# A change to a kernel

A Trainium2 kernel in raw Bass. Each change is traced through the code before it is run; then its result is given, and at the end why.

## The inputs

From the reference program:

~~~python
kernel_name = 'mk_seq_preln_d1_jaxref_r4_335a24'
~~~

The reference program's inputs, by name, type and shape:

~~~text
L0_attn_x: float32 [8, 1024, 256]
L0_attn_ln_g: float32 [256]
L0_attn_ln_b: float32 [256]
L0_attn_W_in: float32 [1024, 256]
L0_attn_conv_w: float32 [512, 4]
L0_attn_conv_b: float32 [512]
L0_attn_W_xp: float32 [48, 512]
L0_attn_W_dt: float32 [512, 16]
L0_attn_b_dt: float32 [512]
L0_attn_A_log: float32 [512, 16]
L0_attn_D: float32 [512]
L0_attn_W_out: float32 [256, 512]
L0_ffn_router_w: float32 [256, 8]
L0_ffn_router_b: float32 [8]
L0_ffn_we_gate: float32 [8, 256, 256]
L0_ffn_we_up: float32 [8, 256, 256]
L0_ffn_we_down: float32 [8, 256, 256]
~~~

## The kernel

This version passes the check below. Parts that the changes do not touch are left out, as marked.

~~~python
from contextlib import ExitStack
import numpy as np
import concourse.bass as bass
from concourse import mybir
F32 = mybir.dt.float32
U32 = mybir.dt.uint32
ALU = mybir.AluOpType
ACT = mybir.ActivationFunctionType
AX_X = mybir.AxisListType.X
P = 128
BATCH, SEQ, DM = 8, 1024, 256
DI, NS, TAPS, RANK = 512, 16, 4, 16
NE = 8
T = 512
NQ = BATCH * SEQ // T
QT = T // P
DC = DM // P
CC = DI // P
R = 4
G = NS // R
J = P // 32
UN = CC * G
EPS = 1e-5
CAP = NQ * T + P
ZERO_PAGE = NE * CAP
ROWS = ZERO_PAGE + P
RW = DM + 2
NOWHERE = 4.0 * NQ * T
LAST = 3 * NE - 2
NTH = 16
FIRST = -UN - 7
SCATTER = 8
LG, PL, WT = 2, 13, 3
NX, NY = 7, 2
# ... lines 35 to 40 stand in the diff
        self.ready = UN * (q + 1)
        self.nk = LAST if q == NQ - 1 else 2 * QT if q > 0 else 1
        self.tiles = before.tiles + before.nk if before else 0
        rows = [(k, t) for k in range(2) for t in range(QT)]
        a_slot = 2 if q >= NQ - 2 else 2
        self.scatter = {row: self.ready + SCATTER + n // a_slot for n, row in enumerate(rows)}
        self.swap = self.scatter[0, QT - 1]
        if q == NQ - 1:
            first = max(self.ready + TAIL_AT, before.at[-1] + 1)
            self.at = [first + k for k in range(self.nk)]
        elif q == NQ - 2:
# ... lines 52 to 89 left out
         3): ["D2"], (-1, 4): ["E2"], (0, 4): ["L2"], (1, 3): ["D3", "E3"], (2, 2): ["L3"], (17, 2): ["O0"],
         (18, 1): ["O1"], (20, 2): ["F0"], (20, 3): ["F1"], (21, 3): ["R0"], (24, 0): ["K0"]}
def listed(table, first, s, place):
    return [(q, k) for q in range(NQ) for k in (table if q > 0 else first).get((s - UN * q, place), [])]
def pieces(s, at, first):
# ... lines 95 to 100 stand in the diff
    return listed(TAKES, TAKES0, s, place)
TURNED, DOWN = [], []
for s in range(FIRST, TOTAL_SLOTS):
    for _ in tiles_in(s - 3, False):
        DOWN.append((s, len(TURNED)))
    for _ in tiles_in(s, False):
        TURNED.append((s, len(DOWN)))
RESULTS_BEFORE = [sum(d[0] < s for d in DOWN) for s, _ in TURNED]
TOKENS_BEFORE = [n for _, n in DOWN]
TOKENS_WITH = [sum(t[0] <= s for t in TURNED) for s, _ in DOWN]
LATE = len(TURNED)
RING = [item for s in range(FIRST, TOTAL_SLOTS) for place in range(5) for item in made_in(s, place)]
MADE = {item: k + 1 for k, item in enumerate(RING)}
TAKEN = {item: k + 1 for k, item in enumerate(RING)}
FIVE = sum(q == 0 and name[0] in "XUWPZ" or name == "D0" and q == 0 for q, name in RING)
# ... lines 116 to 124 left out
def mamba_moe(nc, x, w_in, w_xp, w_dt, w_out, w_moe, chan, a_log, ln_gb, r_w, r_b, consts, out):
    with ExitStack() as ctx:
        def sb(name, shape, dt=F32):
            return ctx.enter_context(nc.sbuf_tensor(name, shape, dt))
        def ps(name, shape):
            return ctx.enter_context(nc.psum_tensor(name, shape, F32))
        def sem(name):
            return ctx.enter_context(nc.semaphore(name))
# ... lines 133 to 140 left out
        d_conv = lies(2048, CC, TAPS, P)
# ... lines 142 to 147 left out
        REPS = 9222
        rep_all = lies(REPS, 2, 2, J * T)
        rep_dt = rep_all[:, :, 0].rearrange("p b (j t) -> p b j t", t=T)
        rep_dtu = rep_all[:, :, 1].rearrange("p b (j t) -> p b j t", t=T)
        hs = lies(REPS + 4 * J * T, 3, J, T)
        w_xp_s = sb("w_xp_s", [P, CC, RANK + 2 * NS])
        w_out_s = sb("w_out_s", [P, CC, DM])
        chan_s = sb("chan_s", [P, CC, TAPS + 3])
        a_s = sb("a_s", [P, UN, J])
# ... lines 157 to 162 left out
        before = const_s[:, P + 32:2 * P + 32]
        ones = const_s[:, 2 * P + 32 + NE:2 * P + 33 + NE].to_broadcast([P, P])
# ... lines 165 to 177 left out
        d_skip = sb("d_skip", [P, CC, P])
# ... lines 179 to 185 left out
        rst = sb("rst", [P, 2, QT, 13])
        halo = sb("halo", [P, CC, TAPS - 1])
        uc = sb("uc", [P, 2, CC, T])
        sz = sb("sz", [P, 2, CC, T])
        t_s = sb("t_s", [P, T])
# ... lines 191 to 196 stand in the diff
        ix = sb("ix", [P, QT, 8], U32)
        gap = sb("gap", [P, QT, 2])
        wv = sb("wv", [P, 2, QT])
        hot = sb("hot", [P, 2, QT, NE])
        r5 = sb("r5", [P, QT + 2, NE])
# ... lines 202 to 225 left out
        dA = ps("dA", [P, J, T])
# ... lines 227 to 230 left out
        bc_d = nc.dram_tensor("bc_d", (2 * NS, T), F32, kind="Internal").ap()
        dt_d = nc.dram_tensor("dt_d", (2, 2, CC, P, T), F32, kind="Internal").ap()
        sorted_x = nc.dram_tensor("sorted_x", (ROWS, RW), F32, kind="Internal").ap()
        s_w = sem("s_w")
        s_w2 = sem("s_w2")
        s_init = sem("s_init")
        s_diag = sem("s_diag")
        s_a = sem("s_a")
# ... lines 239 to 260 left out
        s_dtw = [sem(f"s_dtw{i}") for i in range(2)]
        s_b = [sem(f"s_brow{g}") for g in range(G)]
        s_c = [sem(f"s_crow{g}") for g in range(G)]
        s_rdt = [sem(f"s_rdt{i}") for i in range(2)]
        s_rdtu = [sem(f"s_rdtu{i}") for i in range(2)]
        s_exp = sem("s_exp")
# ... lines 267 to 277 stand in the diff
        s_x2w = sem("s_x2w")
        s_xf = sem("s_xf")
        s_lg = sem("s_lg")
        s_gap = sem("s_gap")
        s_ge = sem("s_ge")
# ... lines 283 to 286 left out
        s_past = sem("s_past")
        s_te = sem("s_te")
        s_sct = [[sem(f"s_sct{k}{i}") for i in range(2)] for k in range(2)]
        s_swap = sem("s_swap")
        s_xt = [sem(f"s_xt{i}") for i in range(NX)]
# ... lines 292 to 298 stand in the diff
        s_tg = sem("s_tg")
        s_td = sem("s_td")
        s_xv = sem("s_xv")
        s_yv = sem("s_yv")
        s_tanh = sem("s_tanh")
# ... lines 304 to 315 left out
        def wait(eng, s, value):
            if value > 0:
                eng.wait_ge(s, value)
# ... lines 319 to 328 left out
        def bank(q, name):
            k = BANK[q, name]
            return dA[:, k - 1, :] if k > 0 else ring[:, :]
        block = ctx.enter_context(nc.Block())
        @block.sync
        def _(sp):
            sp.dma_start(xs[:, 0], x_v[0]).then_inc(s_x[0], 16)
            skip = 2 * P + 32
            for dst, src in ((const_s[:, 0:skip], consts[:, 0:skip]), (const_s[:, skip:], consts[:, skip + P:]), (ln_s[:], ln_gb),
                             (chan_s[:], chan), (w_in_s[:], w_in)):
                sp.dma_start(dst, src).then_inc(s_w, 16)
            for dst, src in ((w_xp_s, w_xp), (w_dt_s, w_dt), (a_s, a_log), (w_out_s, w_out), (rw_s, r_w), (rb_s, r_b)):
                sp.dma_start(dst[:], src).then_inc(s_w2, 16)
# ... lines 342 to 346 left out
            def store_bc(q):
                wait(sp, s_ract, TAKEN[q, "P0"])
                for g in range(G):
                    wait(sp, s_b[g], 64 * q)
                    wait(sp, s_c[g], 64 * q)
                sp.dma_start(bc_d, xd[RANK:RANK + 2 * NS, :]).then_inc(s_bcw, 16)
            def load_b(q, g):
                wait(sp, s_bcw, 16 * q + 16)
                wait(sp, s_dbu, UN * q - G + g + 1)
                for r in range(R):
                    src = bc_d[R * g + r:R * g + r + 1, :].to_broadcast([32, T])
                    sp.dma_start(b_bc[32 * r:32 * r + 32, g, :], src).then_inc(s_b[g], 16)
# ... lines 359 to 374 stand in the diff
            def load_rep(q, c, part):
                used = G * (CC * q + c - 1)
                sp.wait_ge(s_dtw[c % 2], 32 * (2 * q + c // 2 + 1))
                wait(sp, s_exp, J * used)
# ... lines 379 to 386 stand in the diff
            def tile_row(eng, g, k):
                return eng.value_load(tb[0:1, g.b, k:k + 1], min_val=0, max_val=ZERO_PAGE)
            def load_tile(g, k):
                v = g.tiles + k
                if k == 0:
# ... lines 392 to 413 left out
            def no_tokens(e):
                sp.wait_ge(s_none, 2)
                if e < NE:
                    sp.wait_ge(s_pad, 1)
                    at = sp.value_load(te_pad[0:1, e:e + 1], min_val=0, max_val=ZERO_PAGE - T - P)
                    dst, n = sorted_x[bass.ds(at, T + P), :].rearrange("(k p) d -> p k d", p=P), (T + P) // P
                else:
                    dst, n = sorted_x[ZERO_PAGE:ROWS, :].rearrange("(k p) d -> p k d", p=P), 1
                sp.dma_start(dst, nothing.unsqueeze(1).to_broadcast([P, n, RW])).then_inc(s_zero, 16)
            def load_late(e):
                if e < 4:
                    sp.wait_ge(s_ring, max(MADE_ALL[NQ - 1, kind] for kind in "ZW"))
                elif e < 6:
                    sp.wait_ge(s_ring, MADE_ALL[NQ - 1, "D"])
                    sp.wait_ge(s_bcw, 16 * NQ)
                    for i in range(2):
                        sp.wait_ge(s_dtw[i], 64 * NQ)
                else:
# ... lines 432 to 438 stand in the diff
                front = 0 <= q + 1 < NQ
                for p, k in pieces(s, (-4, -1, 1, 6), (-10, -1, 3, 6)):
                    store_dt(p, k)
                if q >= 0 and front and n == 7 or s == -13:
                    store_bc(q + 1)
# ... lines 444 to 450 left out
                    load_tile(g, k)
                if q >= 0 and front and n >= 12:
                    load_b(q + 1, n - 12)
                if s == -12:
                    for g in range(G):
# ... lines 456 to 461 stand in the diff
                    load_rep(q + 1, 0, (0, 1))
                if 0 <= q < NQ and n - 1 in (0, 4, 8):
                    load_rep(q, (n - 1) // G + 1, (2, 3))
                if q >= 0 and front and n - 1 == 12 or s == -9:
                    load_rep(q + 1, 0, (2, 3))
                if n == 0 and 0 <= q < NQ:
                    load_c(q, G - 1)
                if front and n >= 13:
# ... lines 470 to 473 left out
                    for e, at in enumerate((11, 11, 12, 12, 13, 13, 14, 14, 15)):
                        if n == at:
                            no_tokens(e)
            sp.wait_ge(s_add, 16 * TILES)
            sp.wait_ge(s_x2w, 16 * NQ)
# ... lines 479 to 485 stand in the diff
                    last = pe.transpose(bank(q, f"X{c}")[:, i * P:(i + 1) * P], xn[:, i, c * P:(c + 1) * P], ident)
                last.then_inc(s_ring, 1)
            def in_proj(q, ch):
                name = f"U{ch}" if ch < CC else f"Z{ch - CC}"
                pe.wait_ge(s_ract, TAKEN_ALL[q, "X"])
# ... lines 491 to 500 left out
            def x_proj(q):
# ... lines 502 to 504 left out
                for c in range(CC):
                    last = pe.matmul(bank(q, "P0")[0:RANK + 2 * NS, :], w_xp_s[:, c, :], uc[:, q % 2, c, :], start=c == 0, stop=c == CC - 1)
# ... lines 507 to 510 left out
            def out_proj(q, a):
                pe.wait_ge(s_yg, CC * (q + 1))
                pe.wait_ge(s_xs, q + 1)
                for i in range(2 * a, 2 * a + 2):
                    for c in range(CC):
# ... lines 516 to 524 left out
            def router(q):
                pe.wait_ge(s_ract, TAKEN_ALL[q, "F"])
                pe.matmul(ring[:, 0:QT * NE].rearrange("p (i e) -> p i e", e=NE), const_s[0:1, 2 * P + 32 + NE:2 * P + 33 + NE].to_broadcast([1, P]),
                          rb_s[0:1, :].unsqueeze(1).to_broadcast([1, QT, NE]), start=True, stop=False, skip_group_check=True)
# ... lines 529 to 533 left out
            def ranks(q):
# ... lines 535 to 539 left out
                pe.matmul(rows[:, 0:n + 1], ident, r5[:, n:n + 1, :].to_broadcast([P, n + 1, NE]), start=True, stop=False, skip_group_check=True)
                pe.matmul(rows[:, n + 1:n + 2], ident, r5[:, n + 1:n + 2, :], start=False, stop=False, skip_group_check=True)
                for k in range(2):
                    pe.matmul(rows[:, 0:n], before, hot[:, k, 0:n, :], start=False, stop=False, skip_group_check=True)
                    for i in range(n):
                        later = n + 1 - i
                        last = pe.matmul(rows[:, i + 1:n + 2], ones, hot[:, k, i:i + 1, :].to_broadcast([P, later, NE]),
                                         start=False, stop=k == 1 and i == n - 1, skip_group_check=True)
                last.then_inc(s_ring, 1)
            def make(item):
# ... lines 550 to 557 left out
                if kind == "Z":
                    in_proj(q, CC + c)
# ... lines 560 to 567 left out
                if kind == "F":
                    transpose_xf(q, c)
                if kind == "R":
                    router(q)
                if kind == "K":
                    ranks(q)
# ... lines 574 to 586 stand in the diff
                last.then_inc(s_ymm, 1)
            def down(g, k):
                v = g.tiles + k
                pe.wait_ge(s_h, v + 1)
                pe.wait_ge(s_wdn[v % 2], by_parity(v))
                wait(pe, s_yv, v)
# ... lines 593 to 611 left out
                    for c in range(DC):
                        col = c * 2 * DM + f * P
                        last = pe.matmul(p_g[:, f, :], w_e[:, v % 2, col:col + P], xT[:, v % 2, c, :], start=c == 0, stop=c == DC - 1)
                last.then_inc(s_tg, 1)
            def late_transpose(g, k):
# ... lines 617 to 624 stand in the diff
                last.then_inc(s_ta, 1)
            expert = {}
            def late_gate_up(g, k):
                v = g.tiles + k
                pe.wait_ge(s_te, g.q + 1)
                e = expert[v] = pe.value_load(te[0:1, g.b, k:k + 1], min_val=0, max_val=NE - 1)
                pe.wait_ge(s_xv, v + 1)
                if v == LATE:
                    pe.wait_ge(s_yg, CC * NQ)
# ... lines 634 to 639 left out
            def late_turn(g, k):
# ... lines 641 to 643 left out
                for c in range(DC):
                    last = pe.transpose(dA[:, v % 2, c * P:(c + 1) * P], hT[:, v % 2, c, :], ident)
# ... lines 646 to 655 left out
            for s in range(FIRST, TOTAL_SLOTS):
# ... lines 657 to 664 left out
                if 0 < s <= UN * NQ:
                    weigh(s - 1)
# ... lines 667 to 677 left out
                    make(item)
                for item in made_in(s, 3):
                    make(item)
                for item in made_in(s, 4):
                    make(item)
# ... lines 683 to 695 stand in the diff
                act.activation(d_skip[:, c, :], ident, ACT.Copy, scale=chan_s[:, c, TAPS + 2:TAPS + 3]).then_inc(s_diag, 1)
            def totals(q):
                act.wait_ge(s_x[q % 3], 16 * (q // 3 + 1))
                wait(act, s_mean[0], q)
                for i in range(QT):
                    last = act.activation(xs[:, q % 3, i, :], xs[:, q % 3, i, :], ACT.Copy, accum_out=total[:, 0, i:i + 1])
                last.then_inc(s_tot, 1)
            def free(k, q):
# ... lines 704 to 708 left out
                elif q >= 2:
# ... lines 710 to 720 left out
            def norm_x(q):
                act.wait_ge(s_rs[0], q + 1)
                for i in range(QT):
                    last = act.activation(xn[:, i, :], xs[:, q % 3, i, :], ACT.Identity, scale=rst[:, 0, i, 5:6], bias=rst[:, 0, i, 7:8])
                last.then_inc(s_xn, 1)
                act.wait_ge(s_xn, q + 1)
                for i in range(QT):
                    last = act.activation(xs[:, q % 3, i, :], xs[:, q % 3, i, :], ACT.Identity, scale=rst[:, 0, i, 8:9], bias=rst[:, 0, i, 9:10])
                last.then_inc(s_xs, 1)
            def norm_x2(q):
                act.wait_ge(s_rs[1], q + 1)
                for i in range(QT):
                    last = act.activation(xf[:, q % 2, i, 0:DM], xs[:, q % 3, i, :], ACT.Identity, scale=rst[:, 1, i, 1:2], bias=rst[:, 1, i, 3:4])
                last.then_inc(s_xf, 1)
                act.wait_ge(s_tables, 5)
                act.activation(xf[:, q % 2, :, DM + 1].bitcast(U32), token[:, QT * q:QT * q + QT], ACT.Copy).then_inc(s_token, 1)
            def take_u(q, c):
                v = CC * q + c
                if v >= 2:
                    act.wait_ge(s_ring, MADE[(v - 2) // CC, f"W{(v - 2) % CC}"])
                head = zero3[:] if q % 2 == 0 else halo[:, c, :]
                act.activation(ubuf[:, c % 2, 0:TAPS - 1], head, ACT.Copy).then_inc(s_halo, 1)
                act.wait_ge(s_halo, v + 1)
                if q % 2 == 0:
                    act.activation(halo[:, c, :], bank(q, f"U{c}")[:, T - TAPS + 1:T], ACT.Copy)
                act.activation(ubuf[:, c % 2, TAPS - 1:], bank(q, f"U{c}"), ACT.Copy).then_inc(s_ract, 1)
            def take_conv(q, c):
                wait(act, s_yg, CC * (q - 2) + c + 1)
                act.activation(uc[:, q % 2, c, :], bank(q, f"W{c}"), ACT.Identity, bias=chan_s[:, c, TAPS:TAPS + 1]).then_inc(s_ract, 1)
            def take_z(q, c):
                if q >= 2:
                    act.wait_ge(s_ring, MADE_ALL[q - 2, "O"])
                act.activation(sz[:, q % 2, c, :], bank(q, f"Z{c}"), ACT.Copy).then_inc(s_ract, 1)
            def take_xd(q):
                wait(act, s_bcw, 16 * q)
                n = RANK + 2 * NS
                act.activation(xd[0:n, :], bank(q, "P0")[0:n, :], ACT.Copy).then_inc(s_ract, 1)
            def take_dt(q, c):
                wait(act, s_dtw[c % 2], 32 * (2 * q + c // 2))
                act.activation(dtub[:, c % 2, :], bank(q, f"D{c}"), ACT.Abs, bias=chan_s[:, c, TAPS + 1:TAPS + 2])
                act.activation(dtb[:, c % 2, :], bank(q, f"D{c}"), ACT.Relu, bias=chan_s[:, c, TAPS + 1:TAPS + 2]).then_inc(s_ract, 1)
            def exp_abs(q, c):
                v = CC * q + c
                act.wait_ge(s_ract, TAKEN[q, f"D{c}"])
                act.activation(dtub[:, c % 2, :], dtub[:, c % 2, :], ACT.Exp, scale=-1.0).then_inc(s_e, 1)
# ... lines 766 to 769 left out
                act.activation(t_s[:], t_s[:], ACT.Identity, bias=1.0, scale=-1.0).then_inc(s_s, 1)
            def log_one(q, c):
                act.wait_ge(s_t, CC * q + c + 1)
# ... lines 773 to 779 left out
            def take(item):
# ... lines 781 to 791 left out
                if kind == "X":
                    if q >= 1:
                        act.wait_ge(s_ring, MADE_ALL[q - 1, "Z"])
                    act.activation(xnT[:, c, :], bank(*item), ACT.Identity,
                                   scale=ln_s[:, 0, c:c + 1], bias=ln_s[:, 1, c:c + 1]).then_inc(s_ract, 1)
# ... lines 797 to 806 left out
                if kind == "O":
                    wait(act, s_mean[1], q)
                    for i in range(2):
                        last = act.activation(xs[:, q % 3, 2 * c + i, :], ring[:, i * DM:i * DM + DM], ACT.Copy,
                                              accum_out=total[:, 1, 2 * c + i:2 * c + i + 1])
                    last.then_inc(s_ract, 1)
                if kind == "F":
                    if q + 2 < NQ:
                        act.wait_ge(s_ring, MADE_ALL[q + 2, "X"])
                    act.activation(xfT[:, c, :], ring[:], ACT.Copy).then_inc(s_ract, 1)
                if kind == "R":
                    wait(act, s_lg, LG * q)
                    act.activation(lg[:], ring[:, 0:QT * NE].rearrange("p (i e) -> p i e", e=NE), ACT.Copy).then_inc(s_ract, 1)
                if kind == "K":
                    wait(act, s_state, q)
                    act.activation(r5[:], ring[:, 0:(QT + 2) * NE].rearrange("p (i e) -> p i e", e=NE), ACT.Copy).then_inc(s_ract, 1)
            def decay(u, j):
                q, n = u // UN, u % UN
                c = n // G
# ... lines 826 to 849 stand in the diff
            def second_weight(q):
                act.wait_ge(s_w12, WT * (q + 1))
                scattered_all(act, 0, q)
                act.activation(xf[:, q % 2, :, DM], wv[:, 1], ACT.Copy).then_inc(s_swap, 1)
            def take_xt(g, k):
# ... lines 855 to 857 left out
                src = dA[:, 2 + v % 2, 0:DM] if v >= LATE else p_a[:, 0:DM]
                act.activation(xT[:, v % 2], src.rearrange("p (c t) -> p c t", t=P), ACT.Copy).then_inc(s_xv, 1)
            def take_y(g, k):
# ... lines 861 to 865 left out
                act.activation(yt[:, v % NY, :], p_a[:, DM:2 * DM], ACT.Copy, scale=xt[:, v % NX, DM:DM + 1]).then_inc(s_yv, 1)
            def late_take(g, k):
# ... lines 868 to 870 left out
                act.activation(hT2[:, v % 2], dA[:, v % 2, 0:DM].rearrange("p (c t) -> p c t", t=P), ACT.Copy).then_inc(s_th, 1)
            def tanh(g, k):
# ... lines 873 to 875 left out
                act.activation(th[:, v % 2], gate(g, v), ACT.Tanh, scale=0.5).then_inc(s_tanh, 1)
            diagonals(0)
            for s in range(FIRST, TOTAL_SLOTS):
# ... lines 879 to 888 left out
                for p in ahead(s, 9, -19):
                    totals(p)
                if 0 <= s < UN * NQ and q % 2 == 0:
                    keep01(s)
                if n == 3 and 0 <= q - 1 < NQ:
# ... lines 894 to 899 stand in the diff
                    squares(0, p)
                if 0 <= s + 1 < UN * NQ:
                    decay(s + 1, 1)
                for item in taken_in(s, 1):
                    take(item)
                for item in taken_in(s, 2):
                    take(item)
# ... lines 907 to 928 stand in the diff
                    norm_x2(q - 1)
                if s in (FIRST + 3, FIRST + 4, FIRST + 5):
                    diagonals(s - FIRST - 2)
                if s == FIRST + 6:
                    decay_rates()
        @block.vector
        def _(dve):
            def tables():
                dve.wait_ge(s_w, 80)
                dve.tensor_reduce(lane[:, 0:1], before, AX_X, ALU.add).then_inc(s_tables, 1)
                dve.tensor_scalar(r5[:, QT, :], iota, float(CAP), None, ALU.mult).then_inc(s_tables, 1)
                dve.tensor_scalar(r5[:, QT + 1, :], iota, 0.0, None, ALU.mult).then_inc(s_tables, 1)
                dve.wait_ge(s_tables, 1)
                dve.tensor_scalar(lane[:, 1:2], lane[:, 0:1], -1.0, float(P - 1), ALU.mult, ALU.add).then_inc(s_tables, 1)
# ... lines 943 to 976 stand in the diff
                dve.tensor_tensor(sz[:, q % 2, c, :], yps[:], sz[:, q % 2, c, :], ALU.mult).then_inc(s_yg, 1)
            def route(q):
                count = [LG * q]
                def then(ins):
                    ins.then_inc(s_lg, 1)
                    count[0] += 1
                    dve.wait_ge(s_lg, count[0])
# ... lines 984 to 992 left out
                dve.tensor_tensor(hot[:], ix[:, :, 0:2].rearrange("p i k -> p k i").unsqueeze(3).to_broadcast([P, 2, QT, NE]),
                                  iota.unsqueeze(1).unsqueeze(1).to_broadcast([P, 2, QT, NE]), ALU.is_equal).then_inc(s_hot, 1)
            def weights(q):
                count = [WT * q]
                def then(ins):
                    ins.then_inc(s_w12, 1)
                    count[0] += 1
                    dve.wait_ge(s_w12, count[0])
# ... lines 1001 to 1003 left out
                then(dve.tensor_scalar(wv[:, 0], e, 1.0, 2.0, ALU.add, ALU.mult))
                then(dve.reciprocal(w0, wv[:, 0]))
                then(dve.tensor_tensor(wv[:, 1], w0, e, ALU.mult))
            def place(q):
                done = [PL * q]
                def step_of(ins):
                    ins.then_inc(s_place, 1)
                    done[0] += 1
                    return done[0]
# ... lines 1013 to 1019 stand in the diff
                                              rows_k[:, 0 if last else 1:NTH - 1 if last else NTH].unsqueeze(1).to_broadcast([P, NE, NTH - 1]),
                                              ALU.is_gt if last else ALU.is_ge))
                if q == NQ - 2:
                    dve.tensor_copy(te_pad[:], r5[:, QT, :]).then_inc(s_pad, 1)
                dve.wait_ge(s_place, a)
                a2 = step_of(dve.tensor_reduce(posf[:], row2[:], AX_X, ALU.add))
                dve.wait_ge(s_place, b)
                c = step_of(dve.tensor_reduce(count_e[:, 1:NE + 1], full[:, :, 1:NTH], AX_X, ALU.add))
# ... lines 1028 to 1031 left out
                e = step_of(dve.tensor_tensor_scan(upto[:], ones_e.to_broadcast([P, NE + 1]), count_e[:], 0.0, ALU.mult, ALU.add))
                dve.wait_ge(s_place, e)
                f = step_of(dve.tensor_tensor(past[:, 0:nk, 0:NE + 1], upto[:].unsqueeze(1).to_broadcast([P, nk, NE + 1]),
                                              iota_k[:, 0:nk].unsqueeze(2).to_broadcast([P, nk, NE + 1]), ALU.is_le))
                g5 = step_of(dve.scalar_tensor_tensor(base[:, 1:NE + 1], upto[:, 0:NE], -float(P), head[:], ALU.mult, ALU.add))
# ... lines 1037 to 1040 left out
                dve.tensor_reduce(tef[:, 0:nk], past[:, 0:nk, 1:NE], AX_X, ALU.add).then_inc(s_past, 1)
# ... lines 1042 to 1045 left out
                k = step_of(dve.tensor_tensor(past[:, 0:nk], past[:, 0:nk], step[:].unsqueeze(1).to_broadcast([P, nk, NE + 2]), ALU.mult))
                dve.wait_ge(s_place, j)
                dve.scalar_tensor_tensor(r5[:, QT + 1, :], taken[:], -float(P), r5[:, QT + 1, :], ALU.mult, ALU.add).then_inc(s_state, 1)
                dve.tensor_copy(te[:, g.b, 0:nk], tef[:, 0:nk])
                dve.wait_ge(s_place, k)
                m = step_of(dve.tensor_reduce(tbf[:, 0:nk], past[:, 0:nk], AX_X, ALU.add))
# ... lines 1052 to 1054 left out
            def activate(g, k):
                v = g.tiles + k
                dve.wait_ge(s_tanh, v + 1)
                dve.scalar_tensor_tensor(th[:, v % 2], th[:, v % 2], 1.0, gate(g, v), ALU.add, ALU.mult).then_inc(s_ga, 1)
# ... lines 1059 to 1061 left out
                else:
                    dve.wait_ge(s_turn, v - LATE - 1)
                dve.tensor_tensor(hT[:, v % 2], th[:, v % 2], up(g, v), ALU.mult).then_inc(s_h, 1)
            for s in range(FIRST, TOTAL_SLOTS):
                q, n = s // UN, s % UN
                unit = 0 <= s < UN * NQ
# ... lines 1068 to 1075 stand in the diff
                        place(p)
                if unit:
# ... lines 1078 to 1084 stand in the diff
                if tail and n == 0:
                    gated(q - 1, CC - 1)
                if n == 6 and tail:
# ... lines 1088 to 1093 stand in the diff
            pool.memset(base[:, NE + 1:NE + 2], float(ZERO_PAGE)).then_inc(s_init, 1)
            pool.memset(step[:, NE + 1:NE + 2], 1.0).then_inc(s_init, 1)
            pool.memset(count_e[:, 0:1], 0.0).then_inc(s_init, 1)
            pool.memset(xd[:], 0.0).then_inc(s_init, 1)
            pool.memset(nhalf[:], -0.5).then_inc(s_init, 1)
            pool.memset(eps[:], EPS).then_inc(s_init, 1)
            pool.memset(one[:], 1.0).then_inc(s_init, 1)
# ... lines 1101 to 1107 stand in the diff
                    return rst[:, k, :, i]
                def then(dst, a, b, op):
                    pool.tensor_tensor(dst, a, b, op).then_inc(s_pow[k], 1)
                    count[0] += 1
                    pool.wait_ge(s_pow[k], count[0])
                pool.wait_ge(s_sq[k], q + 1)
                wait(pool, s_xs if k == 0 else s_xf, q)
                then(col(12), square[:, k], share[:], ALU.mult)
                then(col(0), col(12), eps[:], ALU.add)
                then(col(1), col(0), nhalf[:], ALU.pow)
                if k == 1:
                    pool.tensor_tensor(col(3), col(11), col(1), ALU.mult).then_inc(s_rs[k], 1)
                    return
                then(col(9), col(11), col(1), ALU.mult)
                then(col(8), col(1), one[:], ALU.add)
                then(col(4), col(1), col(1), ALU.mult)
                then(col(6), col(4), col(12), ALU.mult)
                then(col(10), col(6), eps[:], ALU.add)
                then(col(3), col(10), nhalf[:], ALU.pow)
                pool.tensor_tensor(col(5), col(1), col(3), ALU.mult)
                pool.tensor_tensor(col(7), col(9), col(3), ALU.mult).then_inc(s_rs[k], 1)
            def mean(k, q):
# ... lines 1130 to 1134 left out
                pool.tensor_tensor(rst[:, k, :, 11], total[:, k], mshare[:], ALU.mult).then_inc(s_mean[k], 1)
            def drive(u):
                q, n = u // UN, u % UN
                c, g = n // G, n % G
                pool.wait_ge(s_rdtu[c % 2], 64 * (2 * q + c // 2 + 1))
                pool.wait_ge(s_b[g], 64 * (q + 1))
                wait(pool, s_ymm, u - 2)
                pool.tensor_tensor(hs[:, u % 3], rep_dtu[:, c % 2], b_bc[:, g, :].unsqueeze(1).to_broadcast([P, J, T]), ALU.mult).then_inc(s_dbu, 1)
# ... lines 1143 to 1152 stand in the diff
            def less_lost(q, c):
                v = CC * q + c
                pool.wait_ge(s_l, v + 1)
                pool.wait_ge(s_t, v + 1)
                pool.tensor_tensor(dtub[:, c % 2, :], dtub[:, c % 2, :], t_s[:], ALU.add).then_inc(s_sub, 1)
            def plus_relu(q, c):
                v = CC * q + c
                pool.wait_ge(s_sub, v + 1)
                pool.tensor_tensor(dtb[:, c % 2, :], dtb[:, c % 2, :], dtub[:, c % 2, :], ALU.add).then_inc(s_sp, 1)
            def dtu(q, c):
                pool.wait_ge(s_sp, CC * q + c + 1)
                pool.wait_ge(s_uc, q + 1)
                pool.tensor_tensor(dtub[:, c % 2, :], dtb[:, c % 2, :], uc[:, q % 2, c, :], ALU.mult).then_inc(s_dt, 1)
# ... lines 1166 to 1175 left out
            def add_rows(g, k):
# ... lines 1177 to 1181 left out
                pool.indirect_dma_start(out=out_rows, out_offset=bass.IndirectOffsetOnAxis(ap=number, axis=0), in_=yt[:, v % NY, :], in_offset=None,
                                        bounds_check=NQ * T - 1, oob_is_err=False, compute_op=ALU.add).then_inc(s_add, 16)
            def no_token():
                pool.wait_ge(s_ring, MADE_ALL[NQ - 2, "O"])
                pool.memset(nothing, 0.0).then_inc(s_none, 1)
                pool.wait_ge(s_none, 1)
                pool.memset(nothing[:, DM + 1:DM + 2].bitcast(U32), int(NOWHERE)).then_inc(s_none, 1)
            for s in range(FIRST, TOTAL_SLOTS):
# ... lines 1190 to 1195 stand in the diff
                    add_rows(g, k)
                for g, k in tiles_in(s - 5, True):
                    add_rows(g, k)
                for p, k, t in scattered(s):
# ... lines 1200 to 1207 stand in the diff
                    no_token()
                for p, k in pieces(s, (-8, -3, 0, 2), (-11, -1, 1, 2)):
                    less_lost(p, k)
                if n == 2 and 0 <= q - 1 < NQ:
                    mean(1, q - 1)
                for p, k in pieces(s, (-7, -2, 0, 4), (-11, -1, 1, 4)):
                    plus_relu(p, k)
                for p, k in pieces(s, (-9, -4, -1, 1), (-12, -3, 0, 1)):
                    round_off(p, k)
                for p, k in pieces(s, (-6, -2, 0, 4), (-11, -1, 1, 4)):
                    dtu(p, k)
def program(nc, args):
    mamba_moe(nc, *args)
def kernel(**inputs):
    import concourse.bacc as bacc
    from concourse.bass_utils import run_bass_kernel_spmd
    i = {k[3:]: np.asarray(v) for k, v in inputs.items()}
    def rows(a, k):
        return a.reshape(k, P, -1).transpose(1, 0, 2)
# ... lines 1227 to 1230 left out
    chan = np.concatenate([rows(i["attn_conv_w"], CC)] + [cols(i[n], CC)[:, :, None] for n in
                          ("attn_conv_b", "attn_b_dt", "attn_D")], axis=2)
    a_log = i["attn_A_log"].reshape(CC, J, 32, G, R).transpose(4, 2, 0, 3, 1).reshape(P, UN, J)
# ... lines 1234 to 1241 left out
    arrays = {
        "x": i["attn_x"],
        "w_in": rows(i["attn_W_in"].T, DC),
        "w_xp": rows(i["attn_W_xp"].T, CC),
        "w_dt": w_dt,
        "w_out": rows(i["attn_W_out"].T, CC),
# ... lines 1248 to 1265 left out
~~~

## The check

Each version is built for the chip and then run in the instruction-level simulator with its race detector on. The run must end, and the outputs must be finite and agree with the reference within bounds. A version can fail by a data race, a semaphore race, a deadlock, NaN or inf, wrong values, a read of memory that it has not written, or a refusal by the build. The simulator fills memory that was never written with NaN and refuses most reads of bytes that still belong to an earlier tile.

## Change 1, to the kernel above

~~~diff
--- before.py
+++ after.py
@@ -35,6 +35,15 @@
 LATE_FROM = UN * NQ + 1
 TILE_AT = [17, 20, 22, 24, 26, 28, 29, 31]
 TAIL_AT = 9
+NEVER = 1.0e30
+SLOWEST = -1.0e-26
+POOLED = (1, 4, 7, 10, 13)
+def pooled(u):
+    return u % UN in POOLED
+def pooled_to(u):
+    return sum(pooled(v) for v in range(u + 1))
+def kept_to(u):
+    return u + 1 - pooled_to(u)
 class Batch:
     def __init__(self, q, before):
         self.q, self.b = q, q % 3
@@ -95,6 +104,8 @@
     return [(q, c) for q in range(NQ) for c in range(CC) if s == UN * q + (at if q > 0 else first)[c]]
 def ahead(s, n, second):
     return [q for q in range(NQ) if s == (second if q == 1 else UN * (q - 2) + n)]
+def firsts(s):
+    return [(s // UN, s % UN // G)] if 0 <= s < UN * NQ and s // UN % 2 == 1 and s % G == 0 else []
 def made_in(s, place):
     return listed(MAKES, MAKES0, s, place)
 def taken_in(s, place):
@@ -191,6 +202,8 @@
         b_bc = sb("b_bc", [P, G, T])
         c_bc = sb("c_bc", [P, G, T])
         carry = sb("carry", [P, UN, J])
+        dt0 = sb("dt0", [P, 2, J, 2])
+        e0 = sb("e0", [P, G, J])
         xf = sb("xf", [P, 2, QT, RW])
         lg = sb("lg", [P, QT, NE])
         mx = sb("mx", [P, QT, 8])
@@ -267,11 +280,16 @@
         s_dbu = sem("s_dbu")
         s_scan = sem("s_scan")
         s_carry01 = sem("s_carry01")
-        s_carry2 = sem("s_carry2")
+        s_carry23 = sem("s_carry23")
+        s_m23 = sem("s_m23")
+        s_h23 = sem("s_h23")
+        s_rate = sem("s_rate")
+        s_dt0 = [sem(f"s_dt0{i}") for i in range(2)]
+        s_first = sem("s_first")
+        s_e0 = sem("s_e0")
+        s_w0 = sem("s_w0")
+        s_inject = sem("s_inject")
         s_m01 = sem("s_m01")
-        s_m2 = sem("s_m2")
-        s_h3 = sem("s_h3")
-        s_carry3 = sem("s_carry3")
         s_hp = sem("s_hp")
         s_ymm = sem("s_ymm")
         s_yg = sem("s_yg")
@@ -292,7 +310,6 @@
         s_wall = sem("s_wall")
         s_turn = sem("s_turn")
         s_th = sem("s_th")
-        s_last = sem("s_last")
         s_wgu = [sem(f"s_wgu{i}") for i in range(2)]
         s_wdn = [sem(f"s_wdn{i}") for i in range(2)]
         s_ta = sem("s_ta")
@@ -359,16 +376,17 @@
             def load_c(q, g):
                 used = UN * q - G + g + 1
                 wait(sp, s_bcw, 16 * q + 16)
-                wait(sp, s_m2, used)
-                wait(sp, s_hp, used)
-                if q % 2 == 1:
-                    sp.wait_ge(s_last, UN * (q // 2) + UN - G + g + 1)
+                wait(sp, s_m01, used)
+                wait(sp, s_m23, kept_to(used - 1))
+                wait(sp, s_hp, pooled_to(used - 1))
                 for r in range(R):
                     src = bc_d[NS + R * g + r:NS + R * g + r + 1, :].to_broadcast([32, T])
                     sp.dma_start(c_bc[32 * r:32 * r + 32, g, :], src).then_inc(s_c[g], 16)
             def store_dt(q, c):
                 wait(sp, s_rdt[c % 2], 64 * (2 * (q - 2) + c // 2 + 1))
                 wait(sp, s_rdtu[c % 2], 64 * (2 * (q - 2) + c // 2 + 1))
+                if q % 2 == 1:
+                    wait(sp, s_dt0[c % 2], 64 * (2 * (q // 2 - 1) + c // 2 + 1))
                 sp.wait_ge(s_dt, CC * q + c + 1)
                 for k, src in enumerate((dtb, dtub)):
                     sp.dma_start(dt_d[q % 2, k, c], src[:, c % 2, :]).then_inc(s_dtw[c % 2], 16)
@@ -379,8 +397,15 @@
                 wait(sp, s_dbu, used)
                 for k, (dst, s) in enumerate(((rep_dt, s_rdt), (rep_dtu, s_rdtu))):
                     src = dt_d[q % 2, k, c].rearrange("(j d) t -> d j t", j=J)
+                    skip = 1 if k == 0 else 0
                     for r in part:
-                        sp.dma_start(dst[32 * r:32 * r + 32, c % 2], src).then_inc(s[c % 2], 16)
+                        sp.dma_start(dst[32 * r:32 * r + 32, c % 2, :, skip:], src[:, :, skip:]).then_inc(s[c % 2], 16)
+            def load_first(q, c):
+                sp.wait_ge(s_dtw[c % 2], 32 * (2 * q + c // 2 + 1))
+                wait(sp, s_first, CC * (q // 2) + c - 1)
+                src = dt_d[q % 2, 0, c].rearrange("(j d) t -> d j t", j=J)
+                for r in range(R):
+                    sp.dma_start(dt0[32 * r:32 * r + 32, c % 2], src[:, :, 0:2]).then_inc(s_dt0[c % 2], 16)
             def store_x2(q):
                 wait(sp, s_ract, TAKEN_ALL[q, "O"])
                 sp.dma_start(out_v[q], xs[:, q % 3]).then_inc(s_x2w, 16)
@@ -432,7 +457,7 @@
                     sp.wait_ge(s_exp, J * (UN * NQ - G))
                     sp.wait_ge(s_dbu, UN * NQ - G)
                 sp.dma_start(arena[:, 6 * DM * e:6 * DM * (e + 1)], w_moe[e]).then_inc(s_wall, 16)
-            sp.wait_ge(s_init, 11)
+            sp.wait_ge(s_init, 12)
             sp.wait_ge(s_w2, 96)
             for s in range(FIRST, TOTAL_SLOTS):
                 q, n = s // UN, s % UN
@@ -456,6 +481,10 @@
                         load_b(0, g)
                 if q == NQ - 1 and n in (4, 5, 6, 7, 9, 10, 13, 14):
                     load_late((4, 5, 6, 7, 9, 10, 13, 14).index(n))
+                if 0 <= q < NQ and q % 2 == 1 and n in (0, 4, 8):
+                    load_first(q, n // G + 1)
+                if q >= 0 and front and q % 2 == 0 and n == 12:
+                    load_first(q + 1, 0)
                 if 0 <= q < NQ and n in (0, 4, 8):
                     load_rep(q, n // G + 1, (0, 1))
                 if q >= 0 and front and n == 12 or s == -9:
@@ -479,7 +508,7 @@
         @block.tensor
         def _(pe):
             pe.wait_ge(s_w, 80)
-            pe.wait_ge(s_init, 11)
+            pe.wait_ge(s_init, 12)
             def transpose_x(q, c):
                 pe.wait_ge(s_xn, q + 1)
                 for i in range(QT):
@@ -574,13 +603,14 @@
             def weigh(u):
                 q, n = u // UN, u % UN
                 c, g = n // G, n % G
-                if q % 2 == 0:
-                    pe.wait_ge(s_last, UN * (q // 2) + n + 1)
                 if g == 0:
                     wait(pe, s_yg, CC * q + c)
                     pe.matmul(yps[:], d_skip[:, c, :], uc[:, q % 2, c, :], start=True, stop=False, skip_group_check=True)
-                pe.wait_ge(s_m2, u + 1)
-                pe.wait_ge(s_hp, u + 1)
+                pe.wait_ge(s_m01, u + 1)
+                if pooled(u):
+                    pe.wait_ge(s_hp, pooled_to(u))
+                else:
+                    pe.wait_ge(s_m23, kept_to(u))
                 for j in range(J):
                     last = pe.matmul(yps[32 * j:32 * j + 32, :], sumsel, hs[:, u % 3, j, :],
                                      start=False, stop=g == G - 1, skip_group_check=True)
@@ -617,8 +647,9 @@
                 v = g.tiles + k
                 pe.wait_ge(s_xt[v % NX], 16 * (v // NX + 1))
                 if v == LATE:
-                    pe.wait_ge(s_m2, UN * NQ)
-                    pe.wait_ge(s_h3, UN * NQ)
+                    pe.wait_ge(s_m01, UN * NQ)
+                    pe.wait_ge(s_m23, kept_to(UN * NQ - 1))
+                    pe.wait_ge(s_h23, pooled_to(UN * NQ - 1))
                 wait(pe, s_xv, v - 1)
                 for c in range(DC):
                     last = pe.transpose(dA[:, 2 + v % 2, c * P:(c + 1) * P], xt[:, v % NX, c * P:(c + 1) * P], ident)
@@ -683,13 +714,10 @@
         @block.scalar
         def _(act):
             act.wait_ge(s_w, 80)
-            act.wait_ge(s_init, 11)
+            act.wait_ge(s_init, 12)
             def decay_rates():
                 act.wait_ge(s_w2, 96)
                 act.activation(a_s[:], a_s[:], ACT.Exp).then_inc(s_a, 1)
-                act.wait_ge(s_a, 1)
-                act.activation(a_s[:], a_s[:], ACT.Copy, scale=-1.0).then_inc(s_a, 1)
-                act.wait_ge(s_a, 2)
             def diagonals(c):
                 for k in range(TAPS):
                     act.activation(d_conv[:, c, k, :], ident, ACT.Copy, scale=chan_s[:, c, k:k + 1]).then_inc(s_diag, 1)
@@ -826,24 +854,31 @@
                 act.wait_ge(s_rdt[c % 2], 64 * (2 * q + c // 2 + 1))
                 if u == 0:
                     act.wait_ge(s_ract, TAKEN[RING[FIVE - 1]])
-                wait(act, s_m01 if j < 2 else s_m2 if j == 2 else s_h3, u)
-                if u > 0 and (u - 1) // UN % 2 == 0 and j != 3:
-                    act.wait_ge(s_carry01 if j < 2 else s_carry2, UN * ((u - 1) // UN // 2) + (u - 1) % UN + 1)
+                if u == 0:
+                    act.wait_ge(s_rate, 1)
+                if j < 2:
+                    wait(act, s_m01, u)
+                elif u > 0 and pooled(u - 1):
+                    act.wait_ge(s_h23, pooled_to(u - 1))
+                elif u > 0:
+                    act.wait_ge(s_m23, kept_to(u - 1))
+                if u > 0 and (u - 1) // UN % 2 == 0:
+                    act.wait_ge(s_carry01 if j < 2 else s_carry23, UN * ((u - 1) // UN // 2) + (u - 1) % UN + 1)
                 act.activation(dA[:, j, :], rep_dt[:, c % 2, j, :], ACT.Exp, scale=a_s[:, n, j:j + 1]).then_inc(s_exp, 1)
             def keep01(u):
                 act.wait_ge(s_m01, u + 1)
                 act.activation(carry[:, u % UN, 0:2], dA[:, 0:2, T - 1], ACT.Copy).then_inc(s_carry01, 1)
-            def keep2(u):
-                act.wait_ge(s_m2, u + 1)
-                act.activation(carry[:, u % UN, 2:3], dA[:, 2, T - 1:T], ACT.Copy).then_inc(s_carry2, 1)
-            def keep3(u):
-                q, n = u // UN, u % UN
-                count = UN * (q // 2) + n + 1
-                act.wait_ge(s_h3, u + 1)
-                act.activation(carry[:, n, 3:4], hs[:, u % 3, 3, T - 1:T], ACT.Copy).then_inc(s_carry3, 1)
-                act.wait_ge(s_carry3, count)
-                act.wait_ge(s_c[n % G], 64 * (q + 1))
-                act.activation(hs[:, u % 3, 3, T - 1:T], carry[:, n, 3:4], ACT.Copy, scale=c_bc[:, n % G, T - 1:T]).then_inc(s_last, 1)
+            def keep23(u):
+                if pooled(u):
+                    act.wait_ge(s_h23, pooled_to(u))
+                    ends = hs[:, u % 3, 2:4, T - 1]
+                else:
+                    act.wait_ge(s_m23, kept_to(u))
+                    ends = dA[:, 2:4, T - 1]
+                act.activation(carry[:, u % UN, 2:4], ends, ACT.Copy).then_inc(s_carry23, 1)
+            def first_decay(q, c):
+                act.wait_ge(s_first, CC * (q // 2) + c + 1)
+                act.activation(e0[:], e0[:], ACT.Exp).then_inc(s_e0, 1)
             def gap_exp(q):
                 act.wait_ge(s_gap, q + 1)
                 act.activation(gap[:, :, 1], gap[:, :, 0], ACT.Exp).then_inc(s_ge, 1)
@@ -894,6 +929,8 @@
                     squares(1, q - 1)
                 for g, k in tiles_in(s - 4, True):
                     take_y(g, k)
+                for p, c in firsts(s + 1):
+                    first_decay(p, c)
                 if 0 <= s + 1 < UN * NQ:
                     decay(s + 1, 0)
                 for p in ahead(s, 9, -16):
@@ -907,22 +944,19 @@
                 for p in range(NQ):
                     if s == UN * (p + 1) + 7:
                         gap_exp(p)
-                if 0 <= s + 1 < UN * NQ:
-                    decay(s + 1, 3)
                 for g, k in tiles_in(s - 3, False):
                     take_y(g, k)
                 for item in taken_in(s, 3):
                     take(item)
-                if 0 <= s < UN * NQ and q % 2 == 0:
-                    keep2(s)
                 for item in taken_in(s, 4):
                     take(item)
                 for g, k in tiles_in(s):
                     take_xt(g, k)
+                if 0 <= s < UN * NQ and q % 2 == 0:
+                    keep23(s)
                 if 0 <= s + 1 < UN * NQ:
                     decay(s + 1, 2)
-                if 0 <= s < UN * NQ and q % 2 == 0:
-                    keep3(s)
+                    decay(s + 1, 3)
                 for g, k in tiles_in(s - 1):
                     tanh(g, k)
                 if n == 3 and 0 <= q - 1 < NQ:
@@ -943,34 +977,39 @@
                 dve.wait_ge(s_tables, 4)
                 dve.tensor_scalar(token[:], rows_k, lane[:, 1:2], None, ALU.add).then_inc(s_tables, 1)
                 dve.tensor_scalar(past[:, :, NE + 1], rows_k[:, 0:LAST], 1.0, None, ALU.mult).then_inc(s_tables, 1)
-            def scan(u, j):
+            def rates():
+                dve.wait_ge(s_a, 1)
+                dve.tensor_scalar(a_s[:], a_s[:], -1.0, SLOWEST, ALU.mult, ALU.min).then_inc(s_rate, 1)
+            def add_carry(u):
                 q, n = u // UN, u % UN
-                first = q % 2 == 0
-                init = 0.0 if first else carry[:, n, j:j + 1]
-                out_ap = hs[:, u % 3, j, :] if j == 3 else dA[:, j, :]
-                dve.wait_ge(s_exp, J * u + (1, 2, 4, 3)[j])
                 dve.wait_ge(s_dbu, u + 1)
-                if not first:
-                    dve.wait_ge((s_carry01, s_carry01, s_carry2, s_carry3)[j], UN * (q // 2) + n + 1)
-                return dve.tensor_tensor_scan(out_ap, dA[:, j, :], hs[:, u % 3, j, :], init, ALU.mult, ALU.add)
-            def unit_first(u):
+                dve.wait_ge(s_w0, CC * (q // 2) + n // G + 1)
+                dve.tensor_tensor(hs[:, u % 3, :, 0], hs[:, u % 3, :, 0], carry[:, n, :], ALU.add).then_inc(s_inject, 1)
+            def scan(u, j, out):
+                q, n = u // UN, u % UN
+                dve.wait_ge(s_exp, J * u + j + 2)
+                dve.wait_ge(s_dbu, u + 1)
+                if q % 2 == 1:
+                    dve.wait_ge(s_inject, UN * (q // 2) + n + 1)
+                return dve.tensor_tensor_scan(out.rearrange("p j t -> p (j t)"), dA[:, j:j + 2].rearrange("p j t -> p (j t)"),
+                                              hs[:, u % 3, j:j + 2].rearrange("p j t -> p (j t)"), 0.0, ALU.mult, ALU.add)
+            def weigh(u, j):
                 q, n = u // UN, u % UN
                 g = n % G
-                scan(u, 0)
-                scan(u, 1).then_inc(s_scan, 1)
-                dve.wait_ge(s_scan, 2 * u + 1)
                 dve.wait_ge(s_c[g], 64 * (q + 1))
-                dve.tensor_tensor(hs[:, u % 3, 0:2], dA[:, 0:2], c_bc[:, g, :].unsqueeze(1).to_broadcast([P, 2, T]),
-                                  ALU.mult).then_inc(s_m01, 1)
-            def unit_third(u):
-                scan(u, 3).then_inc(s_h3, 1)
+                return dve.tensor_tensor(hs[:, u % 3, j:j + 2], dA[:, j:j + 2], c_bc[:, g, :].unsqueeze(1).to_broadcast([P, 2, T]), ALU.mult)
+            def unit_first(u):
+                scan(u, 0, dA[:, 0:2]).then_inc(s_scan, 1)
+                dve.wait_ge(s_scan, kept_to(u) + pooled_to(u) + kept_to(u - 1))
+                weigh(u, 0).then_inc(s_m01, 1)
             def unit_second(u):
-                scan(u, 2).then_inc(s_scan, 1)
+                if pooled(u):
+                    scan(u, 2, hs[:, u % 3, 2:4]).then_inc(s_h23, 1)
+                else:
+                    scan(u, 2, dA[:, 2:4]).then_inc(s_scan, 1)
             def unit_last(u):
-                q, n = u // UN, u % UN
-                g = n % G
-                dve.wait_ge(s_scan, 2 * u + 2)
-                dve.tensor_tensor(hs[:, u % 3, 2], dA[:, 2], c_bc[:, g, :], ALU.mult).then_inc(s_m2, 1)
+                dve.wait_ge(s_scan, u + 1 + kept_to(u))
+                weigh(u, 2).then_inc(s_m23, 1)
             def gated(q, c):
                 dve.wait_ge(s_ymm, UN * q + G * (c + 1))
                 dve.wait_ge(s_sz, q + 1)
@@ -1013,7 +1052,7 @@
                 g, last = ALL[q], q == NQ - 1
                 nk = g.nk
                 dve.wait_ge(s_ract, TAKEN[q, "K0"])
-                dve.wait_ge(s_init, 11)
+                dve.wait_ge(s_init, 12)
                 dve.wait_ge(s_tables, 6)
                 a = step_of(dve.tensor_tensor(row2[:], hot[:], r5[:, 0:QT, :].unsqueeze(1).to_broadcast([P, 2, QT, NE]), ALU.mult))
                 b = step_of(dve.tensor_tensor(full[:, :, 1:NTH], r5[:, QT + 1, :].unsqueeze(2).to_broadcast([P, NE, NTH - 1]),
@@ -1068,8 +1107,6 @@
                 tail = 0 <= q - 1 < NQ
                 if unit:
                     unit_first(s)
-                if unit:
-                    unit_third(s)
                 for p in range(NQ):
                     if s == UN * (p + 1) + 8:
                         weights(p)
@@ -1078,7 +1115,9 @@
                     unit_second(s)
                 for g, k in tiles_in(s - 2):
                     activate(g, k)
-                if unit:
+                if (s + 1) // UN % 2 == 1 and 0 <= s + 1 < UN * NQ:
+                    add_carry(s + 1)
+                if unit and not pooled(s):
                     unit_last(s)
                 if unit and n in (4, 8, 12):
                     gated(q, n // G - 1)
@@ -1088,6 +1127,8 @@
                     route(q - 1)
                 if s == FIRST + 4:
                     tables()
+                if s == FIRST + 7:
+                    rates()
         @block.gpsimd
         def _(pool):
             pool.memset(base[:, 0:1], 0.0).then_inc(s_init, 1)
@@ -1101,7 +1142,8 @@
             pool.memset(share[:], 1.0 / DM).then_inc(s_init, 1)
             pool.memset(mshare[:], -1.0 / DM).then_inc(s_init, 1)
             pool.memset(zero3[:], 0.0).then_inc(s_init, 1)
-            pool.wait_ge(s_init, 11)
+            pool.memset(rep_dt[:, :, :, 0], NEVER).then_inc(s_init, 1)
+            pool.wait_ge(s_init, 12)
             def deviation(k, q):
                 count = [(9 if k == 0 else 3) * q]
                 def col(i):
@@ -1143,10 +1185,24 @@
             def weigh(u):
                 q, n = u // UN, u % UN
                 g = n % G
-                pool.wait_ge(s_h3, u + 1)
+                pool.wait_ge(s_h23, pooled_to(u))
+                if q % 2 == 0:
+                    pool.wait_ge(s_carry23, UN * (q // 2) + n + 1)
                 pool.wait_ge(s_c[g], 64 * (q + 1))
-                end = T - 1 if q % 2 == 0 else T
-                pool.tensor_tensor(hs[:, u % 3, 3, 0:end], hs[:, u % 3, 3, 0:end], c_bc[:, g, 0:end], ALU.mult).then_inc(s_hp, 1)
+                pool.tensor_tensor(hs[:, u % 3, 2:4], hs[:, u % 3, 2:4], c_bc[:, g, :].unsqueeze(1).to_broadcast([P, 2, T]),
+                                   ALU.mult).then_inc(s_hp, 1)
+            def first_rates(q, c):
+                pool.wait_ge(s_dt0[c % 2], 64 * (2 * (q // 2) + c // 2 + 1))
+                pool.wait_ge(s_rate, 1)
+                wait(pool, s_w0, CC * (q // 2) + c)
+                pool.tensor_tensor(e0[:], a_s[:, G * c:G * c + G, :], dt0[:, c % 2, :, 0].unsqueeze(1).to_broadcast([P, G, J]),
+                                   ALU.mult).then_inc(s_first, 1)
+            def first_carry(q, c):
+                v = CC * (q // 2) + c
+                pool.wait_ge(s_e0, v + 1)
+                pool.wait_ge(s_carry01, UN * (q // 2) + G * c + G)
+                pool.wait_ge(s_carry23, UN * (q // 2) + G * c + G)
+                pool.tensor_tensor(carry[:, G * c:G * c + G, :], carry[:, G * c:G * c + G, :], e0[:], ALU.mult).then_inc(s_w0, 1)
             def round_off(q, c):
                 pool.wait_ge(s_s, CC * q + c + 1)
                 pool.tensor_tensor(t_s[:], t_s[:], dtub[:, c % 2, :], ALU.add).then_inc(s_t, 1)
@@ -1190,6 +1246,8 @@
                 q, n = s // UN, s % UN
                 if 0 <= s + 1 < UN * NQ:
                     drive(s + 1)
+                for p, c in firsts(s + 1):
+                    first_carry(p, c)
                 for p in ahead(s, 9, -19):
                     mean(0, p)
                 for g, k in tiles_in(s - 4, False):
@@ -1200,8 +1258,10 @@
                     scatter(p, k, t)
                 for p in ahead(s, 10, -16):
                     deviation(0, p)
-                if 0 <= s < UN * NQ:
+                if 0 <= s < UN * NQ and pooled(s):
                     weigh(s)
+                for p, c in firsts(s + 2):
+                    first_rates(p, c)
                 if n == 3 and 0 <= q - 1 < NQ:
                     deviation(1, q - 1)
                 if s == UN * (NQ - 1) + 8:
~~~

### Trace

1. Inventory of the diff.
- Constants NEVER, SLOWEST, POOLED, with the counters `pooled_to` and `kept_to`; `firsts(s)` lists group starts in odd batches.
- New SBUF `dt0` and `e0`. New semaphores s_carry23, s_m23, s_h23, s_rate, s_dt0, s_first, s_e0, s_w0, s_inject. s_carry2, s_carry3, s_m2, s_h3 and s_last go.
- SP: `load_c` waits, one more wait in `store_dt`, `load_rep` skips column 0 of rep_dt, new `load_first`, s_init 12.
- PE: waits of `weigh` and `late_transpose`.
- ACT: `decay_rates` loses the negation; new waits in `decay`; `keep23`, `first_decay`; exp order 0,1,2,3.
- DVE: `rates`, `add_carry`, two-row scans, `weigh(u, j)`, three unit functions, one wait.
- Pool: memset of rep_dt column 0, two-row `weigh`, `first_rates`, `first_carry`.

2. Does one scan over two rows still give two recurrences? The scan runs 1024 elements of `dA[:, j:j+2]`. At element 512 the state must be dropped. rep_dt column 0 is 1e30 and a_s is at most -1e-26, so the exponent is at most -1e4 and the exp is 0. With a_s near -16 the product is -1.6e31, still finite in fp32. State times 0 plus hs column 0 starts the second row cleanly.

3. Who writes rep_dt column 0? The memset covers `rep_dt[:, :, :, 0]`, both buffers and all four rows. `load_rep` writes `1:` for k=0 only, and rep_dtu stays whole. REPS starts at 9222 and ends at 17414, where hs begins. `load_late` 6 and 7 (9216 to 12288) overwrite buffer 0 after `s_exp >= J*(UN*NQ-G)`, past its last exp. Contents below 9222 are partly left out; the printed d_conv ends at 4096. ACT waits s_init 12, and the listed memsets are 11 plus this one.

4. Odd batches: h[0] must be exp(a*dt[0])*carry + dBu[0]. `first_rates` forms a_s[:, 4c:4c+4, :] times dt0[:, c%2, :, 0], shape [P,4,4]. `first_decay` takes the exp, `first_carry` multiplies carry by it, and `add_carry` adds [P,4] to hs column 0. The zero decay then leaves exactly that sum. Even batches start from 0, and SEQ is two batches of 512. The values agree.

5. dt0 counts. q=1: c=0 brings s_dt0[0] to 64 and c=2 to 128; q=3, c=0 to 192. The reader waits 64*(2*1+0+1)=192 for q=3. Reuse by (q,c) needs the reader of c-2, which is count CC*m+c-1, the value waited for. Thus the earlier DMA was complete before the next on that semaphore. For c=0 of the next pair, CC*m-1 is the old c=2. `store_dt(3,0)` waits 64, the load of (1,0); q=1 waits nothing, rightly.

6. Does SP reach its loads in a workable order? Stores of batch q lie at slots -4, -1, 1, 6; `load_first` lies at -4, 0, 4, 8, with the store earlier in SP's slot at -4. Pool reads at -2, 2, 6, 10. Load c=2 at n=4 needs s_first CC*m+1, from Pool at slot -2. No loop.

7. e0 and carry. `first_rates(q,c)` waits s_w0 >= CC*m+c, so the previous multiply has finished with e0. `first_carry` waits s_e0 v+1 and both carry counts UN*m+4c+4, so its group's four ends are kept. `add_carry` waits s_w0 CC*m+n//G+1. The next even batch's keep waits m01 or m23/h23 of its unit, whose scans follow those which waited on s_inject. carry is safe.

8. s_scan. Unit 0: first scan gives 1, the wait is 1+0+0=1; its second scan gives 2, `unit_last` waits 1+1=2. Unit 1 is pooled: first scan gives 3, the wait is 2+kept_to(0)=3; the second scan raises h23 to 1. Unit 2: first gives 4, the wait is 3+kept_to(1)=4; last waits 3+2=5 after the fifth. Unit 255: 256 firsts plus kept_to(254), same form. All exact.

9. Exp counts. Order is now 0,1,2,3 within a unit, and the scan waits 4u+2 or 4u+4. Both rows are ready. The old tuple for order 0,1,3,2 is gone with its use.

10. PSUM banks. Rows 0 and 1 are rewritten after s_m01 u, rows 2 and 3 after h23 pooled_to(u-1) or m23 kept_to(u-1), and after the carry copy in even batches. While ACT writes or copies banks 0 and 1, DVE handles 2 and 3. After `unit_last(s)`, `keep23(s)` reads 2 and 3 while DVE starts on 0 and 1. The next scan of 2:4 waits exps issued behind that copy, themselves waiting on s_carry23. No shared bank.

11. hs slots. The pooled scan writes hs rows 2:4 in place; ACT reads the ends after h23; Pool multiplies after h23 and, in even batches, s_carry23. PE waits m01 plus hp or m23. `drive(u)` waits s_ymm u-2, which covers unit u-3 in the same slot. `add_carry` waits s_dbu u+1. Ordered.

12. c_bc. For q=1, g=1 used=14, unit 13 is pooled: waits are m01 14, m23 kept_to(13)=9, hp 5. For q=0 the values are zero or negative and `wait` skips them. Every reader is covered.

13. Is there a cycle around `add_carry(s+1)` ahead of `unit_last(s)`? Take s=15. DVE needs s_dbu 17 and s_w0 1. Pool at slot 15 does drive(16), then first_carry, needing s_e0 1 and carries up to 4. ACT's first_decay stands ahead of keep23(15), which is what needs `unit_last(15)`. s_first comes from Pool slot 14. At s=19 the same holds, with all carries old. No cycle.

14. Rates. ACT exp at slot -17 raises s_a to 1; DVE waits 1 at slot -16 and raises s_rate. `decay` at u=0 and Pool's first_rates wait for it. Printed lines show no remaining wait for s_a 2.

15. Legality. Pool's new code touches only SBUF: rep_dt, hs, c_bc, a_s, dt0, e0, carry. The scan reads dA from PSUM and hs from SBUF, one PSUM input, and spans two banks; the Trainium skill's advanced-details page allows reading several banks in one instruction. It states no matching line for writes, though dA is contiguous 4-byte data. dt0 and e0 add 128 bytes per partition. Semaphores rise by a handful.

16. Tail. `late_transpose` waits m01 256, all m23 and all h23, so banks 0 to 3 are free; the last batch is odd, so no keep reads remain.

17. Weighing. Nothing printed fails. The riskiest new access is `add_carry` on carry and hs column 0, closed by the s_dbu and s_w0 waits and by `dve.wait_ge(s_inject, ...)` in scan. Residual doubt lies in left-out arena lines and the two-bank PSUM scan output. The forecast is that the version will pass.

Verdict before the run: it passes the check (chance of passing: 85 in 100).

### Result

The version deadlocked.

~~~text
DeadlockException: Deadlock detected!
simulate(): machine quiescent with 24 timeline(s) still parked — deadlock:
  Core 0: PL waits for ACT, ACT waits for PL.
  Core 0: PL is stuck at I-28736 (EventSemaphore, just before kernel.py:1192): s_carry23 (Sem151) is 1 and must be >= 2. ACT I-15260 (Activation, kernel.py:878) would add 1, but comes 2 instructions after I-15256, where ACT is stuck; 126 more instructions would add to it.
  Core 0: ACT is stuck at I-15256 (Activation, kernel.py:796): s_sub (Sem132) is 2 and must be >= 3. PL I-28740 (TensorTensor, kernel.py:1213) would add 1, but comes 3 instructions after I-28736, where PL is stuck; 61 more instructions would add to it.
  Core 0: PE is stuck at I-7245 (Matmult, kernel
~~~

## Trying a fix

Pool (PL) stands in `weigh(1)` for `s_carry23` 2. `keep23(1)` raises it, but ACT is stuck ahead of that at `s_sub` 3. The increment to 3 is `less_lost(0, 2)`, listed for slot 1 and standing behind `weigh(1)` in Pool's loop. ACT's wait is likely in the left-out lines after `exp_abs`, for item `E3` at slot 1, place 3, which reuses `t_s`. The added `pool.wait_ge(s_carry23, ...)` set it off: Pool's weighing formerly waited for no ACT copy. The message is cut at PE. One repair is to issue Pool's softplus work before that wait. Moving `weigh(s)` to the slot's end also covers other pooled slots, such as `round_off` at n = 7 and `less_lost` at n = 13; an earlier `keep23` could wait on DVE work that needs later ACT takes.

~~~diff
--- before.py
+++ after.py
@@ -1259,6 +1259,4 @@
                 for p in ahead(s, 10, -16):
                     deviation(0, p)
-                if 0 <= s < UN * NQ and pooled(s):
-                    weigh(s)
                 for p, c in firsts(s + 2):
                     first_rates(p, c)
@@ -1277,4 +1275,6 @@
                 for p, k in pieces(s, (-6, -2, 0, 4), (-11, -1, 1, 4)):
                     dtu(p, k)
+                if 0 <= s < UN * NQ and pooled(s):
+                    weigh(s)
 def program(nc, args):
     mamba_moe(nc, *args)
~~~

In slot 1 `less_lost(0, 2)` and `round_off(0, 3)` now precede `weigh(1)`, so ACT reaches `keep23(1)` and Pool gets its count. No count or buffer changes, and PE and SP ask for that product only in later slots. The new risk is that `weigh` now waits behind ACT-fed work in odd batches too. Left-out take tables for later batches could hide a dependence on the next Pool slot, and later faults remain unseen. Chance of passing: 77 in 100.

The patched version passed the check.

The run confirms that the reordered Pool slot ends the deadlock and that every checked output agrees; the patched version was not run on a chip. By the line offsets of the diff, line 796 of the message is line 768 before the change, so ACT's s_sub wait does belong to the left-out lines after `exp_abs`; that it is for E3 and guards `t_s` stays inferred, because those lines are not printed. The patch cures the cycle and keeps the change's arithmetic and waits. It gives up issuing `weigh(s)` ahead of Pool's softplus work, in odd batches too, where `weigh` has no s_carry23 wait.

## Why change 1 failed

The rule that decides the case comes from the code and the message: each engine's stream stops at an unmet wait, so an instruction that another engine needs must not stand behind a wait on that engine's later work. The Trainium skill's PSUM page calls the ScalarE and GpSimdE queues strict FIFO, so a chip would hang as well; not run.

Before the change, Pool's `weigh` stood in the same place but waited only on s_h3 and s_c. `end = T - 1 if q % 2 == 0 else T` left the last column to ACT's `keep3`, so Pool needed no late carry copy.

The trace in hindsight. Step 13 was too narrow. It asked about a cycle only around `add_carry(s+1)`, tried slots 15 and 19, and closed with "No cycle"; nothing in the runs contradicts that for `add_carry`, but it says nothing about `weigh`. Step 11 listed "in even batches, s_carry23" for Pool's multiply and ended "Ordered", assuming that a wait which orders the data can also be reached. No step placed the s_carry23 wait of Pool's `weigh` among its neighbours in either engine's slot. Step 17 was then false in saying "Nothing printed fails" and in leaving doubt only about the arena lines and the two-bank PSUM scan output.

The printed code gave reason to look. ACT issues `keep23(s)` only after the takes of places 3 and 4, and the printed table has E3 at `(1, 3)`. Pool's `less_lost`, which reads the single buffer t_s, stood behind `weigh(s)`.

The counts of steps 3, 5, 8 and 12, recomputed, hold, and the patched version runs with them unchanged.

To carry over. When a change makes one in-order engine wait for an instruction of another engine, list everything that other engine must pass first and check that none of it needs, directly or through a third engine, work the first engine issues after the new wait. Do this at the first slots too, where the start-up schedule differs.
